# Byte-addressed view of the K/V table for the single-row loads on the sync and scalar queues

A Trainium2 kernel in raw Bass, reviewed for correctness before it was run.

## The reference

~~~python
import numpy as np
import jax
import jax.numpy as jnp
def _softmax(x, axis=-1):
    return jax.nn.softmax(x, axis=axis)
def _gelu(x):
    return jax.nn.gelu(x, approximate=True)
def _silu(x):
    return jax.nn.silu(x)
def _sigmoid(x):
    return jax.nn.sigmoid(x)
def _layernorm(x, axis=-1, eps=1e-05):
    m = jnp.mean(x, axis=axis, keepdims=True)
    v = jnp.var(x, axis=axis, keepdims=True)
    return (x - m) / jnp.sqrt(v + eps)
def _scatter_add(tgt, idx, src, axis=0):
    return tgt.at[idx].add(src)
def _segment_sum(src, seg, n):
    return jax.ops.segment_sum(src, seg, n)
kernel_name = 'mk_gnn_resnorm_d1_gnn_r8_f50dca'
def setup_inputs(seed: int=0):
    np.random.seed(seed)
    _w = jnp.asarray
    def _rec_inputs():
        import jax
        import jax.numpy as jnp
        _gk = jax.random.key(seed)
        x = -0.0001006 + 1 * jax.random.normal(jax.random.fold_in(_gk, 1), (6250, 96), jnp.float32)
        src = jax.random.randint(jax.random.fold_in(_gk, 2), (100000,), 0, 6250, jnp.int32)
        dst = jnp.minimum((6250 * jax.random.uniform(jax.random.fold_in(_gk, 3), (100000,)) ** 2.0).astype(jnp.int32), 49999)
        _o = jnp.argsort(dst, stable=True)
        src = src[_o]
        dst = dst[_o]
        edge_attr_96 = 5.93493e-05 + 1.00006 * jax.random.normal(jax.random.fold_in(_gk, 11), (100000, 96), jnp.float32)
        return (x, src, dst, edge_attr_96)
    x, src, dst, edge_attr_96 = _rec_inputs()
    def _L0_gnn_setup():
        import jax, jax.numpy as jnp
        import numpy as np
        N_NODES = 6250
        N_EDGES = 100000
        IN_DIM = 96
        NUM_HEADS = 8
        HEAD_DIM = IN_DIM // NUM_HEADS
        key = jax.random.key(seed)
        ks = jax.random.split(key, 11)
        s = 1.0 / np.sqrt(IN_DIM)
        return {'x': jax.random.normal(ks[0], (N_NODES, IN_DIM), dtype=jnp.float32), 'edge_index': jax.random.randint(ks[1], (2, N_EDGES), 0, N_NODES, dtype=jnp.int64), 'edge_attr': jax.random.normal(ks[2], (N_EDGES, IN_DIM), dtype=jnp.float32), 'Wq': jax.random.normal(ks[3], (IN_DIM, IN_DIM), dtype=jnp.float32) * s, 'bq': jax.random.normal(ks[4], (IN_DIM,), dtype=jnp.float32) * s, 'Wk': jax.random.normal(ks[5], (IN_DIM, IN_DIM), dtype=jnp.float32) * s, 'bk': jax.random.normal(ks[6], (IN_DIM,), dtype=jnp.float32) * s, 'We': jax.random.normal(ks[7], (IN_DIM, IN_DIM), dtype=jnp.float32) * s, 'be': jax.random.normal(ks[8], (IN_DIM,), dtype=jnp.float32) * s, 'Wv': jax.random.normal(ks[9], (IN_DIM, IN_DIM), dtype=jnp.float32) * s, 'bv': jax.random.normal(ks[10], (IN_DIM,), dtype=jnp.float32) * s}
    _L0_gnn_all = _L0_gnn_setup()
    _L0_gnn_in = {k: v for k, v in _L0_gnn_all.items() if k in ('Wq', 'bq', 'Wk', 'bk', 'We', 'be', 'Wv', 'bv')}
    del _L0_gnn_all
    return {'x': x, 'src': src, 'dst': dst, 'edge_attr_96': edge_attr_96, 'L0_gnn_Wq': _L0_gnn_in['Wq'], 'L0_gnn_bq': _L0_gnn_in['bq'], 'L0_gnn_Wk': _L0_gnn_in['Wk'], 'L0_gnn_bk': _L0_gnn_in['bk'], 'L0_gnn_We': _L0_gnn_in['We'], 'L0_gnn_be': _L0_gnn_in['be'], 'L0_gnn_Wv': _L0_gnn_in['Wv'], 'L0_gnn_bv': _L0_gnn_in['bv']}
def reference(x, src, dst, edge_attr_96, L0_gnn_Wq, L0_gnn_bq, L0_gnn_Wk, L0_gnn_bk, L0_gnn_We, L0_gnn_be, L0_gnn_Wv, L0_gnn_bv):
    import jax
    import jax.numpy as jnp
    def _L0_gnn_ref(x, edge_index, edge_attr, Wq, bq, Wk, bk, We, be, Wv, bv):
        import jax, jax.numpy as jnp
        import numpy as np
        N_NODES = 6250
        N_EDGES = 100000
        IN_DIM = 96
        NUM_HEADS = 8
        HEAD_DIM = IN_DIM // NUM_HEADS
        N = x.shape[0]
        H, D = (NUM_HEADS, HEAD_DIM)
        Q_h = (x @ Wq + bq).reshape(N, H, D)
        K_h = (x @ Wk + bk).reshape(N, H, D)
        V_h = (x @ Wv + bv).reshape(N, H, D)
        E = (edge_attr @ We + be).reshape(-1, H, D)
        src_idx = edge_index[0]
        dst_idx = edge_index[1]
        src = K_h[src_idx]
        dest = Q_h[dst_idx]
        score = src * dest / jnp.sqrt(jnp.asarray(D, x.dtype))
        score = score * E
        score = jnp.exp(jnp.clip(score.sum(-1, keepdims=True), -5.0, 5.0))
        msg = V_h[src_idx] * score
        wV = jax.ops.segment_sum(msg, dst_idx, num_segments=N)
        Z = jax.ops.segment_sum(score, dst_idx, num_segments=N)
        h_out = wV / (Z + 1e-06)
        return h_out.reshape(N, H * D)
    edge_index = jnp.stack([src, dst])
    x = _layernorm(x + _L0_gnn_ref(x, edge_index, edge_attr_96, L0_gnn_Wq, L0_gnn_bq, L0_gnn_Wk, L0_gnn_bk, L0_gnn_We, L0_gnn_be, L0_gnn_Wv, L0_gnn_bv), axis=-1)
    return x
_drawn_inputs = setup_inputs
def setup_inputs(seed=0):
    import zlib
    import numpy as np
    out = dict(_drawn_inputs(seed))
    spreads = {}
    factors = {}
    for name, (base, spread) in spreads.items():
        noise = np.random.default_rng([zlib.crc32(name.encode()), seed]).standard_normal(out[name].shape)
        drawn = base * np.exp(spread * noise) if base else spread * noise
        out[name] = jnp.asarray(drawn.astype(out[name].dtype))
    for name, factor in factors.items():
        out[name] = (out[name] * factor).astype(out[name].dtype)
    return out
~~~

## The kernel before

This version passed the check below.

Parts that the change does not touch are left out, as marked.

~~~python
import math
from contextlib import ExitStack
import numpy as np
import concourse.bass as bass
from concourse import mybir
F32 = mybir.dt.float32
BF16 = mybir.dt.bfloat16
I32 = mybir.dt.int32
U32 = mybir.dt.uint32
ALU = mybir.AluOpType
ACT = mybir.ActivationFunctionType
AX_X = mybir.AxisListType.X
P = 128
N_NODES, N_EDGES = 6250, 100000
HEADS, HEAD_DIM = 8, 12
DIM = HEADS * HEAD_DIM
SUMS = DIM + HEADS
EPS_Z, EPS_NORM, CLIP = 1e-6, 1e-5, 5.0
GROUP_TILES = 4
GROUP = GROUP_TILES * P
GROUPS = -(-N_EDGES // GROUP)
TILES = -(-N_EDGES // P)
EDGES_PADDED = GROUPS * GROUP
PAIRS = GROUPS // 2
QUAD = 4
QUADS = GROUPS // QUAD
WINDOW = 80
EARLY = 9
NODE_TILES = -(-N_NODES // P)
TABLE_TILES = NODE_TILES + 1
TABLE_ROWS = TABLE_TILES * P
STAGE = 10
STAGES = TABLE_TILES // STAGE
KVQ = 3 * DIM
X_PARTS = 10
X_PARTS_FROM, X_PARTS_EVERY = 16, 4
SPAN = 512
SPANS = -(-(N_NODES + 1) // SPAN)
ACC_NODES = SPANS * SPAN
FINAL_TILES = 4
STEP_NODES = FINAL_TILES * P
LAST_TILES = 3
FIRST_TILES = [*range(0, NODE_TILES - LAST_TILES, FINAL_TILES), NODE_TILES - LAST_TILES, NODE_TILES]
STEPS = len(FIRST_TILES) - 1
FINAL_RING = 3
KV_RING, EA_RING, REL_RING, QWIN_RING, PICK_RING, MSG_RING = 13, 8, 8, 8, 4, 4
QE_RING = 3
SYNC_TILES, SYNC_ROWS = ((82, 0, 4), (154, 0, 4), (190, 0, 2)), 28
SCALAR_TILES, SCALAR_ROWS = ((130, 0, 4), (190, 2, 4)), 17
ROW_GROUPS = sorted({group for group, _, _ in SYNC_TILES + SCALAR_TILES})
POOL_GROUPS = [group for group in range(GROUPS) if group not in ROW_GROUPS]
FIRST_QUAD = 1
NUMBERS, ACT_NUMBERS = 32, 24
GENERAL, WINDOWED, STREAMED = 0, 1, 2
IN_TABLES = "node numbers below N_NODES, and N_NODES where edges are padded"
IN_RANGE = "the least of node numbers below N_NODES, and of N_NODES where edges are padded"
FINISHED_AFTER = [math.ceil(N_EDGES / GROUP * math.sqrt(first * P / N_NODES) + 0.4) for first in FIRST_TILES[1:STEPS]]
TURNED, WEIGHED, SUMMED, ADDED = 2, 3, 5, 5
LAG_TRANSPOSE, LAG_DIVIDE, LAG_RSTD, LAG_SHIFT, LAG_NORMALISE = 7, 7, 8, 9, 10
STREAMED_STEPS = sum(after + LAG_NORMALISE < GROUPS + ADDED for after in FINISHED_AFTER)
def tiles_of(group):
    return min(GROUP_TILES, TILES - group * GROUP_TILES)
def edges_in(tile):
    return min(P, N_EDGES - tile * P)
def kv_slot(group):
    if group in ROW_GROUPS:
        return KV_RING + ROW_GROUPS.index(group)
    i = POOL_GROUPS.index(group)
    return KV_RING + i if i < len(ROW_GROUPS) else (i - len(ROW_GROUPS)) % KV_RING
def kv_fetched(group):
    return sum(tiles_of(g) for g in POOL_GROUPS if g <= group and kv_slot(g) == kv_slot(group))
def rows_of(tiles):
    return [(group, t * P + p) for group, first, end in tiles for t in range(first, end) for p in range(P)]
def rows_in(quad, tiles, per_quad):
    first = (quad - FIRST_QUAD) * per_quad
    return rows_of(tiles)[first:first + per_quad] if quad >= FIRST_QUAD else []
def steps_at(group, lag, streamed):
    return [s for s in range(STREAMED_STEPS) if FINISHED_AFTER[s] + lag == group] if streamed else []
def node_bank(step, streamed):
    return (FINISHED_AFTER[step] if streamed and step < STREAMED_STEPS else step) % 2
def steps_left(streamed):
    return range(STREAMED_STEPS if streamed else 0, STEPS)
def tiles_in(step):
    return FIRST_TILES[step + 1] - FIRST_TILES[step]
def stores_of(step):
    first, n = FIRST_TILES[step], tiles_in(step)
    whole = min(n, N_NODES // P - first)
    return [(0, whole, P)] * (whole > 0) + [(whole, 1, N_NODES % P)] * (whole < n)
def stores_before(step):
    return sum(len(stores_of(s)) for s in range(step % FINAL_RING, step, FINAL_RING))
def build(nc, xT, x_rows, src_cols, src_sync, src_scalar, dst_cols, dst_rows, eaT, weights, biases, ones, out):
    assert GROUPS % QUAD == 0 and TABLE_TILES % STAGE == 0 and STAGE % 2 == 0
    assert N_NODES + WINDOW <= ACC_NODES and N_NODES + P <= TABLE_ROWS + 1
    assert all(FIRST_TILES[step] == min(step * FINAL_TILES, NODE_TILES - LAST_TILES)
               for step in range(STREAMED_STEPS + 1))
    assert X_PARTS_FROM + X_PARTS * X_PARTS_EVERY < FINISHED_AFTER[0]
    assert EA_RING == REL_RING == QWIN_RING and WINDOW <= P
    assert PICK_RING > ADDED - WEIGHED and MSG_RING >= ADDED - TURNED and QE_RING > TURNED
    assert SUMS * FINAL_TILES + WINDOW <= 512 and LAG_TRANSPOSE == SUMMED + 2
    for tiles, per_quad in ((SYNC_TILES, SYNC_ROWS), (SCALAR_TILES, SCALAR_ROWS)):
        for i, (group, _) in enumerate(rows_of(tiles)):
            assert QUAD * (FIRST_QUAD + i // per_quad + 1) < group < GROUPS - 1
    assert QUAD + SYNC_ROWS <= NUMBERS and SCALAR_ROWS <= ACT_NUMBERS and len(ROW_GROUPS) < EARLY <= KV_RING - 4
    assert ROW_GROUPS[0] > EARLY + KV_RING
    assert EARLY < KV_RING and tiles_of(EARLY) == GROUP_TILES
    kv_table = nc.dram_tensor("kv_table", [TABLE_ROWS, 2 * DIM], F32).ap()
    q_table = nc.dram_tensor("q_table", [TABLE_ROWS, DIM], F32).ap()
    rel_rows_dram = nc.dram_tensor("rel_rows_dram", [GROUPS, GROUP], BF16).ap()
    base_dram = nc.dram_tensor("base_dram", [GROUPS], F32).ap()
    span_dram = nc.dram_tensor("span_dram", [GROUPS], F32).ap()
    with ExitStack() as ctx:
        def sb(name, shape, dt):
            return ctx.enter_context(nc.sbuf_tensor(name, shape, dt))
        def two_banks(name):
            return ctx.enter_context(nc.psum_tensor(name, [P, 2, 512], F32))
        def sem(name):
            return ctx.enter_context(nc.semaphore(name))
        numbers = sb("numbers", [1, QUADS, NUMBERS], I32)
        act_numbers = sb("act_numbers", [1, QUADS, ACT_NUMBERS], I32)
        kv = sb("kv", [P, KV_RING + len(ROW_GROUPS), GROUP_TILES, 2 * DIM], F32)
        spare = kv[:, EARLY:KV_RING].rearrange("p s t d -> p (s t d)")
        iota_i = spare[:, 0:SPAN].bitcast(I32)
        rows_rel = spare[0:PAIRS, SPAN:SPAN + GROUP].bitcast(BF16).rearrange("p (j e) -> p j e", j=2)
        rows_i = spare[0:PAIRS, SPAN + GROUP:SPAN + 3 * GROUP].bitcast(I32).rearrange("p (j e) -> p j e", j=2)
        iota = sb("iota", [P, SPAN], F32)
        part_i = sb("part_i", [P, 1], I32)
        neg_part = sb("neg_part", [P, 1], F32)
        ident = sb("ident", [P, P], F32)
        eps_norm = sb("eps_norm", [P, 1], F32)
        x_both = sb("x_both", [P, TABLE_ROWS], F32)
        x_t = x_both[0:DIM + 1, :]
        x_n = x_both[:, 0:TABLE_TILES * DIM].rearrange("p (t d) -> p t d", d=DIM)
        w_all = sb("w_all", [P, 4 * DIM], F32)
        w_kvq, w_kv = w_all[0:DIM + 1, 0:KVQ], w_all[0:DIM + 1, 0:2 * DIM]
        w_q, w_e = w_all[0:DIM + 1, 2 * DIM:KVQ], w_all[:, KVQ:4 * DIM]
        early_t = sb("early_t", [DIM + 1, 2, GROUP], F32)
        node_stage = sb("node_stage", [P, 2, STAGE, KVQ], F32)
        stage_row = node_stage[:].rearrange("p a t d -> p (a t d)")
        result_cols, msg_cols = 2 * FINAL_RING * FINAL_TILES * DIM, MSG_RING * GROUP_TILES * SUMS
        results = stage_row[:, 0:result_cols].rearrange(
            "p (b s t d) -> p b s t d", b=2, s=FINAL_RING, t=FINAL_TILES)
        msg = stage_row[:, result_cols:][:, 0:msg_cols].rearrange(
            "p (s t c) -> p s t c", s=MSG_RING, t=GROUP_TILES)
        pick = stage_row[:, result_cols + msg_cols:][:, 0:PICK_RING * GROUP_TILES * WINDOW].rearrange(
            "p (s t n) -> p s t n", s=PICK_RING, t=GROUP_TILES)
        h, y = results[:, 0], results[:, 1]
        src_idx = sb("src_idx", [P, GROUPS * GROUP_TILES], U32)
        dst_idx = sb("dst_idx", [P, GROUPS * GROUP_TILES], U32)
        dst_f = sb("dst_f", [P, GROUPS * GROUP_TILES], F32)
        rel_f = sb("rel_f", [P, GROUPS * GROUP_TILES], F32)
        base_all = sb("base_all", [P, GROUPS], F32)
        row_min = sb("row_min", [PAIRS, 2], F32)
        row_max = sb("row_max", [PAIRS, 2], F32)
        row_span = sb("row_span", [PAIRS, 2], F32)
        span_row = sb("span_row", [1, GROUPS], F32)
        span_max = sb("span_max", [1, 1], F32)
        least_after = sb("least_after", [1, STREAMED_STEPS], F32)
        step_end = sb("step_end", [1, STREAMED_STEPS], F32)
        room = sb("room", [1, STREAMED_STEPS], F32)
        room_min = sb("room_min", [1, 1], F32)
        fits = sb("fits", [1, 1], F32)
        streams = sb("streams", [1, 1], F32)
        path_i = sb("path_i", [1, 1], I32)
        ea = sb("ea", [P, EA_RING, GROUP], F32)
        rel_bc = sb("rel_bc", [WINDOW, REL_RING, GROUP], BF16)
        q_win = sb("q_win", [P, QWIN_RING, DIM], F32)
        distance = sb("distance", [WINDOW, 2, GROUP], BF16)
        pick_t = sb("pick_t", [P, 3, GROUP], F32)
        kq = sb("kq", [P, 2, GROUP_TILES, DIM], F32)
        e_t = sb("e_t", [DIM, 2, GROUP], F32)
        qe_t = sb("qe_t", [DIM, QE_RING, GROUP], F32)
        clipped = sb("clipped", [P, 2, GROUP_TILES, HEADS], F32)
        acc_t = sb("acc_t", [SUMS, ACC_NODES], F32)
        rows_f = acc_t[0:PAIRS, 0:2 * GROUP].rearrange("p (j e) -> p j e", j=2)
        g_src = sb("g_src", [P, GROUP_TILES], U32)
        g_dst = sb("g_dst", [P, GROUP_TILES], U32)
        g_dst_f = sb("g_dst_f", [P, GROUP_TILES], F32)
        g_q = q_win[:, 0:GROUP_TILES, :]
        g_pick = kv[:, EARLY:].rearrange("p s t d -> p (s t d)")[:, 0:GROUP_TILES * SPAN].rearrange(
            "p (t n) -> p t n", t=GROUP_TILES)
        z_inv = sb("z_inv", [P, FINAL_RING, FINAL_TILES, HEADS], F32)
        z_eps = sb("z_eps", [P, FINAL_RING, FINAL_TILES, HEADS], F32)
        stats = sb("stats", [P, FINAL_RING, FINAL_TILES, 6], F32)
        moments = sb("moments", [P, FINAL_RING, FINAL_TILES, 2], F32)
        log_var = sb("log_var", [P, FINAL_RING, FINAL_TILES], F32)
        rstd = sb("rstd", [P, FINAL_RING, FINAL_TILES], F32)
        shift = sb("shift", [P, FINAL_RING, FINAL_TILES], F32)
        ps_table = [two_banks(name) for name in ("ps_eq", "ps_eq_qe", "ps_qe_seg", "ps_last")]
        banks = [pair[:, i, :] for pair in ps_table for i in range(2)]
        ps_eq, ps_qe, ps_seg, ps_dve = banks[0:3], banks[3:5], banks[5:7], banks[7]
        ps_early_kv, ps_early_t = banks[0:4], banks[6:8]
        window_iota = ps_dve[:, 0:WINDOW]
        score = ps_dve[:, 2 * P:2 * P + 2 * GROUP_TILES * HEADS].rearrange(
            "p (b t h) -> p b t h", b=2, t=GROUP_TILES)
        weight = ps_dve[:, 3 * P:3 * P + GROUP_TILES * HEADS].rearrange("p (t h) -> p t h", t=GROUP_TILES)
        ps_node = [bank[:, WINDOW:WINDOW + FINAL_TILES * SUMS] for bank in ps_seg]
        l_x = [sem(f"l_x{i}") for i in range(STAGES)]
        l_w = sem("l_w")
        l_src_early = sem("l_src_early")
        l_src = sem("l_src")
        l_rows = sem("l_rows")
        l_numbers = sem("l_numbers")
        l_act_numbers = sem("l_act_numbers")
        l_dst = sem("l_dst")
        l_xn = sem("l_xn")
        c_xones = sem("c_xones")
        c_ones = sem("c_ones")
        c_ones_ea = sem("c_ones_ea")
        c_iota = sem("c_iota")
        c_id0 = sem("c_id0")
        c_ident = sem("c_ident")
        c_float = sem("c_float")
        c_acc = sem("c_acc")
        c_zero_w = sem("c_zero_w")
        c_zero = sem("c_zero")
        c_wq = sem("c_wq")
        c_window = sem("c_window")
        t_mm = sem("t_mm")
        t_copy = sem("t_copy")
        d_table = [sem(f"d_table{i}") for i in range(2)]
        x_tr = sem("x_tr")
        x_copy = sem("x_copy")
        x_mm = sem("x_mm")
        x_kv = sem("x_kv")
        r_chain = sem("r_chain")
        r_store = sem("r_store")
        r_rel = sem("r_rel")
        r_load = sem("r_load")
        r_cols = sem("r_cols")
        r_ready = sem("r_ready")
        e_kv = [sem(f"e_kv{i}") for i in range(KV_RING + len(ROW_GROUPS))]
        e_rows = {group: [sem(f"e_rows{group}_{t}") for t in range(GROUP_TILES)] for group in ROW_GROUPS}
        e_ea = [sem(f"e_ea{i}") for i in range(EA_RING // 2)]
        e_rel = [sem(f"e_rel{i}") for i in range(REL_RING // 2)]
        e_qwin = [sem(f"e_qwin{i}") for i in range(QWIN_RING)]
        e_dist = sem("e_dist")
        e_pt = sem("e_pt")
        e_e = sem("e_e")
        e_q = sem("e_q")
        e_kq = sem("e_kq")
        e_copy = sem("e_copy")
        e_qe = sem("e_qe")
        e_turn = sem("e_turn")
        e_sum = sem("e_sum")
        e_clip = sem("e_clip")
        e_weight = sem("e_weight")
        e_exp = sem("e_exp")
        e_msg = sem("e_msg")
        e_seg = sem("e_seg")
        e_acc = sem("e_acc")
        g_free = sem("g_free")
        g_idx = sem("g_idx")
        g_step = sem("g_step")
        g_gather = sem("g_gather")
        g_ea = sem("g_ea")
        g_e = sem("g_e")
        g_clip = sem("g_clip")
        g_exp = sem("g_exp")
        g_pk = sem("g_pk")
        g_seg = sem("g_seg")
        g_chain = sem("g_chain")
        g_acc = sem("g_acc")
        f_tr = sem("f_tr")
        f_z = sem("f_z")
        f_div = sem("f_div")
        f_hx = sem("f_hx")
        f_stats = sem("f_stats")
        f_moments = sem("f_moments")
        f_log = sem("f_log")
        f_rstd = sem("f_rstd")
        f_shift = sem("f_shift")
        f_y = sem("f_y")
        f_y_last = sem("f_y_last")
        f_out = [sem(f"f_out{i}") for i in range(FINAL_RING)]
        early_cols = EARLY * GROUP_TILES
        kv_store = kv_table.rearrange("(t p) d -> p t d", p=P)
        q_store = q_table.rearrange("(t p) d -> p t d", p=P)
        def path_of(eng):
            eng.wait_ge(r_ready, 1)
            return eng.value_load(path_i[0:1, 0:1], min_val=GENERAL, max_val=STREAMED)
        def bases_of(engine, quad):
            return nc.values_load_multi_w_load_instructions(
                numbers[0:1, quad, 0:QUAD], engines=[engine], min_val=0, max_val=N_NODES,
                skip_runtime_bounds_check_because=IN_RANGE)[1]
        def load_row(eng, group, row, number):
            t, p = divmod(row, P)
            if p == 0:
                eng.wait_ge(e_msg, ROW_GROUPS.index(group) + 1)
            eng.dma_start(kv[p:p + 1, kv_slot(group), t, :], kv_table[bass.ds(number, 1), :]
                          ).then_inc(e_rows[group][t], 16)
        def all_tables_stored(eng):
            for i in range(2):
                eng.wait_ge(d_table[i], 32 * len(range(i, STAGES, 2)))
        def by_path(eng, path, windowed, general):
            with eng.If(path == STREAMED):
                windowed(True)
            with eng.Else():
                with eng.If(path == WINDOWED):
                    windowed(False)
                with eng.Else():
                    general()
        block = ctx.enter_context(nc.Block())
        @block.sync
        def _(sp):
            sp.dma_start(src_idx[:, 0:early_cols], src_cols[:, 0:early_cols]).then_inc(l_src_early, 16)
            sp.dma_start(w_all[0:DIM, :], weights).then_inc(l_w, 16)
            for i in range(STAGES):
                cols = slice(i * STAGE * P, (i + 1) * STAGE * P)
                sp.dma_start(x_t[0:DIM, cols], xT[:, cols]).then_inc(l_x[i], 16)
                if i == 0:
                    sp.wait_ge(c_zero_w, 1)
                    sp.dma_start(w_all[DIM:DIM + 1, :], biases).then_inc(l_w, 16)
                    sp.dma_start(src_idx[:, early_cols:], src_cols[:, early_cols:]).then_inc(l_src, 16)
            sp.wait_ge(r_chain, 6)
            sp.dma_start(base_dram.rearrange("(n j) -> n j", j=2), row_min[:]).then_inc(r_store, 16)
            sp.dma_start(span_dram.rearrange("(n j) -> n j", j=2), row_span[:]).then_inc(r_store, 16)
            sp.dma_start(rel_rows_dram.rearrange("(n j) e -> n j e", j=2), rows_rel).then_inc(r_rel, 16)
            for i in range(STAGES):
                sp.wait_ge(t_copy, (i + 1) * STAGE // 2)
                sp.dma_start(kv_store[:, i * STAGE:(i + 1) * STAGE, :], node_stage[:, i % 2, :, 0:2 * DIM]
                             ).then_inc(d_table[i % 2], 16)
                sp.dma_start(q_store[:, i * STAGE:(i + 1) * STAGE, :], node_stage[:, i % 2, :, 2 * DIM:KVQ]
                             ).then_inc(d_table[i % 2], 16)
                if i == 0:
                    sp.wait_ge(r_store, 32)
                    sp.dma_start(base_all[:], base_dram.rearrange("(o n) -> o n", o=1).to_broadcast([P, GROUPS])
                                 ).then_inc(r_load, 16)
                    sp.dma_start(span_row[:], span_dram.rearrange("(o n) -> o n", o=1)).then_inc(r_load, 16)
            def load_features(group):
                slot = group % EA_RING
                sp.dma_start(ea[0:DIM, slot:slot + 2, :], eaT[:, group * GROUP:(group + 2) * GROUP]
                             ).then_inc(e_ea[slot // 2], 16)
            def load_rows(group):
                slot = group % REL_RING
                rows = rel_rows_dram[group:group + 2, :].rearrange("(o n) e -> o n e", o=1)
                sp.dma_start(rel_bc[:, slot:slot + 2, :], rows.to_broadcast([WINDOW, 2, GROUP])
                             ).then_inc(e_rel[slot // 2], 16)
            def load_window(group, base):
                sp.dma_start(q_win[0:WINDOW, group % QWIN_RING, :], q_table[bass.ds(base, WINDOW), :]
                             ).then_inc(e_qwin[group % QWIN_RING], 16)
            sp.wait_ge(l_numbers, 16)
            sp.wait_ge(r_rel, 16)
            for group in range(0, EA_RING, 2):
                load_features(group)
                load_rows(group)
            path = path_of(sp)
            def store_result(step):
                slot = step % FINAL_RING
                if step < STEPS - 1:
                    sp.wait_ge(f_y, step + 1)
                else:
                    sp.wait_ge(f_y_last, tiles_in(step))
                for tile, n, rows in stores_of(step):
                    first = (FIRST_TILES[step] + tile) * P
                    sp.dma_start(out[first:first + (n - 1) * P + rows, :].rearrange("(t p) d -> p t d", p=rows),
                                 y[0:rows, slot, tile:tile + n, :]).then_inc(f_out[slot], 16)
            def all_stored():
                for slot in range(FINAL_RING):
                    sp.wait_ge(f_out[slot], 16 * sum(len(stores_of(s)) for s in range(slot, STEPS, FINAL_RING)))
            def numbers_of(quad, n):
                return nc.values_load_multi_w_load_instructions(
                    numbers[0:1, quad, 0:n], engines=[mybir.EngineType.SP], min_val=0, max_val=N_NODES,
                    skip_runtime_bounds_check_because=IN_TABLES)[1]
            def windowed(streamed):
                all_tables_stored(sp)
                stored = 0
                sp.wait_ge(c_zero, 3)
                for quad in range(QUADS):
                    rows = rows_in(quad, SYNC_TILES, SYNC_ROWS)
                    loaded = numbers_of(quad, QUAD + len(rows))
                    for i in range(QUAD):
                        group = quad * QUAD + i
                        if group >= EA_RING and i % 2 == 0:
                            sp.wait_ge(e_dist, group + 1 - REL_RING + 1)
                            load_rows(group)
                            sp.wait_ge(e_q, group + 1 - EA_RING + 1)
                            load_features(group)
                        load_window(group, loaded[i])
                        for (row_group, row), number in [*zip(rows, loaded[QUAD:])][i::QUAD]:
                            load_row(sp, row_group, row, number)
                    while (streamed and stored < STREAMED_STEPS
                           and FINISHED_AFTER[stored] + LAG_NORMALISE < QUAD * (quad - 2)):
                        store_result(stored)
                        stored += 1
                for step in range(stored, STEPS):
                    store_result(step)
                all_stored()
            def general():
                for slot in range(EA_RING // 2):
                    sp.wait_ge(e_ea[slot], 16)
                    sp.wait_ge(e_rel[slot], 16)
                with sp.Fori(0, GROUPS) as group:
                    sp.wait_ge(g_free, group + 1)
                    sp.dma_start(ea[0:DIM, 0, 0:GROUP], eaT[:, bass.ds(group * GROUP, GROUP)]).then_inc(g_ea, 16)
                for step in range(STEPS):
                    store_result(step)
                all_stored()
            by_path(sp, path, windowed, general)
        @block.gpsimd
        def _(pool):
            nc.gpsimd.memset(ident[:], 0.0).then_inc(c_id0, 1)
            pool.wait_ge(c_id0, 1)
            nc.gpsimd.affine_select(out=ident[:], in_=ident[:], compare_op=ALU.not_equal, fill=1.0, base=0,
                                    pattern=[[-1, P]], channel_multiplier=1).then_inc(c_ident, 1)
            nc.gpsimd.iota(iota_i, pattern=[[1, SPAN]], base=0, channel_multiplier=0).then_inc(c_iota, 1)
            nc.gpsimd.iota(part_i[:], pattern=[[1, 1]], base=0, channel_multiplier=1).then_inc(c_iota, 1)
            def gather(rows, table, group, t, semaphore):
                tile = group * GROUP_TILES + t
                n = edges_in(tile)
                pool.indirect_dma_start(rows[0:n, :], None, table,
                                        bass.IndirectOffsetOnAxis(ap=src_idx[0:n, tile:tile + 1], axis=0)
                                        ).then_inc(semaphore, 16)
            pool.wait_ge(l_src_early, 16)
            for group in range(EARLY):
                for t in range(GROUP_TILES):
                    gather(kv[:, kv_slot(group), t, 0:DIM], x_rows, group, t, e_kv[kv_slot(group)])
            pool.wait_ge(l_src, 16)
            pool.wait_ge(r_rel, 16)
            all_tables_stored(pool)
            path = path_of(pool)
            def windowed(streamed):
                for i, group in enumerate(POOL_GROUPS[EARLY:], EARLY):
                    if i >= KV_RING + len(ROW_GROUPS):
                        pool.wait_ge(e_msg, POOL_GROUPS[i - KV_RING] + 1)
                    for t in range(tiles_of(group)):
                        gather(kv[:, kv_slot(group), t, :], kv_table, group, t, e_kv[kv_slot(group)])
            def general():
                pool.wait_ge(l_dst, 16)
                pool.wait_ge(x_kv, 2 * EARLY)
                with pool.Fori(0, GROUPS) as group:
                    pool.wait_ge(g_free, group + 1)
                    cols = bass.ds(group * GROUP_TILES, GROUP_TILES)
                    nc.gpsimd.tensor_copy(g_src[:], src_idx[:, cols]).then_inc(g_idx, 1)
                    nc.gpsimd.tensor_copy(g_dst[:], dst_idx[:, cols]).then_inc(g_idx, 1)
                    pool.wait_ge(g_idx, group * 2 + 2)
                    pool.sem_inc(g_step, 1)
                    for t in range(GROUP_TILES):
                        pool.indirect_dma_start(
                            kv[:, 0, t, :], None, kv_table,
                            bass.IndirectOffsetOnAxis(ap=g_src[:, t:t + 1], axis=0)).then_inc(g_gather, 16)
                        pool.indirect_dma_start(
                            g_q[:, t, :], None, q_table,
                            bass.IndirectOffsetOnAxis(ap=g_dst[:, t:t + 1], axis=0)).then_inc(g_gather, 16)
            by_path(pool, path, windowed, general)
        @block.scalar
        def _(act):
            act.dma_start(rows_i, dst_rows).then_inc(l_rows, 16)
            act.dma_start(x_t[DIM:DIM + 1, :], ones[0:1, :]).then_inc(c_xones, 16)
            act.dma_start(dst_idx[:], dst_cols).then_inc(l_dst, 16)
            act.dma_start(early_t[DIM:DIM + 1, :, :], ones[0:1, 0:2 * GROUP]).then_inc(c_ones, 16)
            nc.scalar.preload_act_table_set("natural_log_exp_and_others")
            for pair in range(TABLE_TILES // 2):
                stage, t = divmod(2 * pair, STAGE)
                if stage >= 2 and t == 0:
                    act.wait_ge(d_table[stage % 2], 32 * (stage // 2))
                act.wait_ge(t_mm, pair + 1)
                nc.scalar.copy(node_stage[:, stage % 2, t:t + 2, :], ps_table[pair % 4][:, :, 0:KVQ]
                               ).then_inc(t_copy, 1)
            def early_kv(group):
                for half in range(2):
                    act.wait_ge(x_mm, 2 * group + half + 1)
                    nc.scalar.copy(kv[:, kv_slot(group), 2 * half:2 * half + 2, :],
                                   ps_early_kv[(2 * group + half) % 4][:, 0:4 * DIM].rearrange(
                                       "p (t d) -> p t d", t=2)).then_inc(x_kv, 1)
            act.dma_start(numbers[:, :, QUAD:QUAD + SYNC_ROWS], src_sync).then_inc(l_numbers, 16)
            act.dma_start(act_numbers[:, :, 0:SCALAR_ROWS], src_scalar).then_inc(l_act_numbers, 16)
            act.wait_ge(c_zero, 3)
            act.dma_start(ea[DIM:DIM + 1, :, :], ones[0:1, 0:EA_RING * GROUP]).then_inc(c_ones_ea, 16)
            for group in range(EARLY):
                early_kv(group)
            act.wait_ge(c_float, 2)
            act.wait_ge(l_act_numbers, 16)
            path = path_of(act)
            def load_x_by_node(part):
                tiles = slice(part * TABLE_TILES // X_PARTS, (part + 1) * TABLE_TILES // X_PARTS)
                act.dma_start(x_n[:, tiles, :], x_rows.rearrange("(t p) d -> p t d", p=P)[:, tiles, :]
                              ).then_inc(l_xn, 16)
            def make_pick_t(group):
                n = tiles_of(group) * P
                slot, b = group % REL_RING, group % 2
                act.wait_ge(e_rel[slot // 2], 16 * (group // REL_RING + 1))
                if group >= 3:
                    act.wait_ge(e_q, group - 2)
                nc.scalar.activation(distance[:, b, 0:n], rel_bc[:, slot, 0:n], ACT.Abs,
                                     bias=neg_part[0:WINDOW, :]).then_inc(e_dist, 1)
                act.wait_ge(e_dist, group + 1)
                nc.scalar.activation(pick_t[0:WINDOW, group % 3, 0:n], distance[:, b, 0:n], ACT.Relu,
                                     bias=1.0, scale=-1.0).then_inc(e_pt, 1)
            def copy_features(group):
# ... lines 490 to 519 left out
            def numbers_of(quad):
                return list(nc.values_load_multi_w_load_instructions(
                    act_numbers[0:1, quad, 0:len(rows_in(quad, SCALAR_TILES, SCALAR_ROWS))],
                    engines=[mybir.EngineType.Activation], min_val=0, max_val=N_NODES,
                    skip_runtime_bounds_check_because=IN_TABLES)[1])
            def rows_at(group):
# ... lines 526 to 562 left out
        def _(dve):
# ... lines 564 to 641 left out
            def times_keys(group):
                n, slot = tiles_of(group), kv_slot(group)
                if group in ROW_GROUPS:
                    for t in range(n):
# ... lines 646 to 650 left out
                dve.wait_ge(e_turn, group + 1)
                nc.vector.tensor_tensor(kq[:, group % 2, 0:n, :], kv[:, slot, 0:n, 0:DIM],
                                        ps_qe[group % 2][:, 0:n * DIM].rearrange("p (t d) -> p t d", t=n),
                                        ALU.mult).then_inc(e_kq, 1)
# ... lines 655 to 665 left out
            def weigh_v(group):
# ... lines 667 to 669 left out
                nc.vector.tensor_tensor(
                    m[:, :, 0:DIM].rearrange("p t (h d) -> p t h d", h=HEADS),
                    kv[:, kv_slot(group), 0:n, DIM:2 * DIM].rearrange("p t (h d) -> p t h d", h=HEADS),
                    weight[:, 0:n, :].unsqueeze(3).to_broadcast([P, n, HEADS, HEAD_DIM]), ALU.mult
                ).then_inc(e_msg, 1)
            bases = {}
            def accumulate(group):
                if group % QUAD == 0:
                    bases.update(enumerate(bases_of(mybir.EngineType.DVE, group // QUAD), group))
                if group >= GROUPS - (ADDED - WEIGHED):
                    dve.wait_ge(e_acc, group)
                dve.wait_ge(e_seg, group + 1)
                window = acc_t[:, bass.ds(bases[group], WINDOW)]
                nc.vector.tensor_tensor(window, window, ps_seg[group % 2][0:SUMS, 0:WINDOW], ALU.add
                                        ).then_inc(e_acc, 1)
# ... lines 685 to 753 left out
            def general():
# ... lines 755 to 758 left out
                with dve.Fori(0, GROUPS) as group:
                    done = [0]
                    def then(instruction):
                        done[0] += 1
                        instruction.then_inc(g_chain, 1)
                        dve.wait_ge(g_chain, group * per_group + done[0])
                    cols = bass.ds(group * GROUP_TILES, GROUP_TILES)
                    then(nc.vector.tensor_copy(g_dst_f[:], dst_f[:, cols]))
                    dve.wait_ge(g_gather, group * (32 * GROUP_TILES) + 32 * GROUP_TILES)
                    then(nc.vector.tensor_tensor(kq[:, 0], g_q[:], kv[:, 0, :, 0:DIM], ALU.mult))
                    dve.wait_ge(g_e, group + 1)
                    then(nc.vector.tensor_tensor(kq[:, 1], kq[:, 0], ps_eq[0][:, 0:GROUP_TILES * DIM].rearrange(
# ... lines 771 to 776 left out
                    then(nc.vector.tensor_tensor(
                        heads(m[:, :, 0:DIM]), heads(kv[:, 0, :, DIM:2 * DIM]),
                        m[:, :, DIM:SUMS].unsqueeze(3).to_broadcast([P, GROUP_TILES, HEADS, HEAD_DIM]), ALU.mult))
                    for span in range(SPANS):
# ... lines 781 to 792 left out
        def _(pe):
# ... lines 794 to 806 left out
            def early_transpose(group):
                pe.wait_ge(e_kv[kv_slot(group)], 16 * GROUP_TILES)
                if group >= 2:
                    pe.wait_ge(x_copy, group - 1)
                for t in range(GROUP_TILES):
                    last = nc.tensor.transpose(ps_early_t[group % 2][0:DIM, t * P:(t + 1) * P],
                                               kv[:, kv_slot(group), t, 0:DIM], ident[:])
                last.then_inc(x_tr, 1)
            def early_products(group):
# ... lines 816 to 916 left out
def kernel(x, src, dst, edge_attr_96, L0_gnn_Wq, L0_gnn_bq, L0_gnn_Wk, L0_gnn_bk, L0_gnn_We, L0_gnn_be,
# ... lines 918 to 943 left out
    ap = {n: nc.dram_tensor(n, a.shape, mybir.dt.from_np(a.dtype), kind="ExternalInput").ap()
          for n, a in arrays.items()}
    out = nc.dram_tensor("out", [N_NODES, DIM], F32, kind="ExternalOutput").ap()
# ... lines 947 to 951 left out
~~~

## The change

Four groups of edges get their K/V rows through single-row DMAs from the sync and scalar queues instead of the gpsimd gathers. The change gives these loads a flat uint8 view of `kv_table`, laid out as one long row, so that each load is one contiguous run of `8 * DIM` = 768 bytes placed by a register. With a unit step in the view, the register needs no multiplication by the row length before the DMA is issued. The destination row in `kv` is seen as bytes too, so both sides keep one dtype and one size.

~~~diff
--- before.py
+++ after.py
@@ -271,8 +271,9 @@
         f_shift = sem("f_shift")
         f_y = sem("f_y")
         f_y_last = sem("f_y_last")
         f_out = [sem(f"f_out{i}") for i in range(FINAL_RING)]
+        kv_bytes = kv_table.bitcast(mybir.dt.uint8).rearrange("(o n) d -> o (n d)", o=1)
         early_cols = EARLY * GROUP_TILES
         kv_store = kv_table.rearrange("(t p) d -> p t d", p=P)
         q_store = q_table.rearrange("(t p) d -> p t d", p=P)
         def path_of(eng):
@@ -285,9 +286,9 @@
         def load_row(eng, group, row, number):
             t, p = divmod(row, P)
             if p == 0:
                 eng.wait_ge(e_msg, ROW_GROUPS.index(group) + 1)
-            eng.dma_start(kv[p:p + 1, kv_slot(group), t, :], kv_table[bass.ds(number, 1), :]
+            eng.dma_start(kv[p:p + 1, kv_slot(group), t, :].bitcast(mybir.dt.uint8), kv_bytes[:, bass.ds(number, 8 * DIM)]
                           ).then_inc(e_rows[group][t], 16)
         def all_tables_stored(eng):
             for i in range(2):
                 eng.wait_ge(d_table[i], 32 * len(range(i, STAGES, 2)))
~~~

## The check

The check is the build for the chip, then a run in the instruction-level simulator with its race detector on. The run must end, and the outputs must be finite and agree with the reference within bounds. The ways it can end:

A. it passes
B. a data race: two accesses to the same memory (SBUF, PSUM or DRAM) that nothing orders, a PSUM bank conflict among them
C. a semaphore race: a wait that different increments can meet, or an increment or clear that is not ordered with a wait and can change what the wait sees
D. deadlock or hang: instructions wait on each other for ever, whether the build finds the cycle, the simulator stops, or the run times out
E. NaN or inf turns up in an output or on the way
F. wrong values: finite, but they differ from the reference by more than the check allows
G. a read of memory that was never written or still holds another tile's data, or an access out of bounds
H. the build refuses the kernel: no space, an operand or instruction that the hardware rules do not allow, or a check of the builder such as low-precision accumulation
I. the chip stops the program with an error

## The review, before the run

**Units of the dynamic offset (least trust).** `kv_table` is `[TABLE_ROWS, 2 * DIM]` F32, which is [6400, 192], so one row is 768 bytes. `kv_bytes` is `[1, 4915200]` uint8 with a step of 1. The old source was `kv_table[bass.ds(number, 1), :]`, where the slice scaled `number` by 192 floats. The new source is `kv_bytes[:, bass.ds(number, 8 * DIM)]`, which starts at byte `number`, where row `number` starts at byte `768 * number`.

Nothing else supplies the factor. `numbers_of` still declares `max_val=N_NODES` and `IN_TABLES` ("node numbers below N_NODES"). `src_sync` and `src_scalar` are filled in code that the diff does not touch. A correctly scaled offset would reach about 4.8 million. Only number 0 fetches the right row.

**What arrives instead.** Starts lie in 0..6250, so every load reads bytes 0..7017, inside table rows 0 to 9. About three quarters of the node numbers are not multiples of 4, so their floats are assembled across word boundaries.
- At byte offset 1 or 2 the exponent comes mostly or wholly from low mantissa bytes. At offset 3 it comes from high mantissa bits.
- An all-ones exponent therefore has a chance of roughly 1/256 per value.
- `SYNC_TILES` holds 10 tiles and `SCALAR_TILES` 6, which is 2048 rows. About 1536 of them are misaligned, with 192 values each, so about 295,000 values and on the order of a thousand NaN or inf. Many others are near 1e30.

**Whether it reaches the output.** `times_keys` multiplies the K half into `kq`. The clip may or may not absorb a NaN there, but the V half has no clip. `weigh_v` multiplies V by `weight` into `msg`. The segment matmul then contracts over edges, where 0 × NaN is NaN, so one bad V value spoils its column for all 80 window nodes. `accumulate` adds that into `acc_t`, and the layer norm spreads it along each node's row.

**Whether the path runs.** Destinations follow 6250·u², so 512 edges span at most about 64 nodes on average, below `WINDOW` = 80. The windowed branch is therefore expected, and both of its forms use `load_row`. The first such group is 82.

**Ordering on `kv_table`.** On the sync queue `all_tables_stored(sp)` still precedes the loads. The scalar queue's call site is not shown and is unchanged. The bytes now read belong to the first stage's store, a part of what was already waited for. No new race is seen.

**Ordering on `kv` slots.** `eng.wait_ge(e_msg, ROW_GROUPS.index(group) + 1)` still guards reuse. The destination bytes are the same 768 in the same partition.

**Semaphores.** There is one DMA per row, each adding 16 to `e_rows[group][t]`, and 128 rows per tile give 2048 as before. No wait changes, so no deadlock is seen.

**Shapes, dtypes, build.** The destination slice `[1, 192]` F32 becomes `[1, 768]` uint8, and the source slice is `[1, 768]` uint8. No cast arises, which matters on these hardware queues: the Trainium skill's page "DMA: Bandwidth & Descriptors" ties DMA casts to the gpsimd path. Byte data may start anywhere, so alignment raises no objection and cannot expose the mistake. `(o n) d -> o (n d)` merges contiguous dims. Size-changing bitcasts already appear in `rows_rel`; on a DRAM AP the form is new here, a small risk.

**Bounds and uninitialised reads.** The largest end is 6250 + 768 = 7018, far below 4915200, so no bounds check fires. All bytes read were stored.

**Wrong but finite.** Aligned numbers give finite wrong rows. The NaN and inf from misaligned rows should be reported before any tolerance comparison.

A 2%, B 2%, C 1%, D 1%, E 81%, F 7%, G 2%, H 3%, I 1%.

Forecast: E.

## The result

The version produced NaN or inf.

~~~text
NonfiniteError: kv has 156 nan elements, 0.3173828125%
~~~

## The repair

A later version passed the same check. Against the failing version:

~~~diff
--- before.py
+++ after.py
@@ -43,18 +43,19 @@
 FIRST_TILES = [*range(0, NODE_TILES - LAST_TILES, FINAL_TILES), NODE_TILES - LAST_TILES, NODE_TILES]
 STEPS = len(FIRST_TILES) - 1
 FINAL_RING = 3
 KV_RING, EA_RING, REL_RING, QWIN_RING, PICK_RING, MSG_RING = 13, 8, 8, 8, 4, 4
 QE_RING = 3
 SYNC_TILES, SYNC_ROWS = ((82, 0, 4), (154, 0, 4), (190, 0, 2)), 28
 SCALAR_TILES, SCALAR_ROWS = ((130, 0, 4), (190, 2, 4)), 17
 ROW_GROUPS = sorted({group for group, _, _ in SYNC_TILES + SCALAR_TILES})
 POOL_GROUPS = [group for group in range(GROUPS) if group not in ROW_GROUPS]
+PACED_FROM = 32
 FIRST_QUAD = 1
 NUMBERS, ACT_NUMBERS = 32, 24
 GENERAL, WINDOWED, STREAMED = 0, 1, 2
 IN_TABLES = "node numbers below N_NODES, and N_NODES where edges are padded"
 IN_RANGE = "the least of node numbers below N_NODES, and of N_NODES where edges are padded"
 FINISHED_AFTER = [math.ceil(N_EDGES / GROUP * math.sqrt(first * P / N_NODES) + 0.4) for first in FIRST_TILES[1:STEPS]]
 TURNED, WEIGHED, SUMMED, ADDED = 2, 3, 5, 5
 LAG_TRANSPOSE, LAG_DIVIDE, LAG_RSTD, LAG_SHIFT, LAG_NORMALISE = 7, 7, 8, 9, 10
 STREAMED_STEPS = sum(after + LAG_NORMALISE < GROUPS + ADDED for after in FINISHED_AFTER)
@@ -96,18 +97,19 @@
     assert X_PARTS_FROM + X_PARTS * X_PARTS_EVERY < FINISHED_AFTER[0]
     assert EA_RING == REL_RING == QWIN_RING and WINDOW <= P
     assert PICK_RING > ADDED - WEIGHED and MSG_RING >= ADDED - TURNED and QE_RING > TURNED
     assert SUMS * FINAL_TILES + WINDOW <= 512 and LAG_TRANSPOSE == SUMMED + 2
     for tiles, per_quad in ((SYNC_TILES, SYNC_ROWS), (SCALAR_TILES, SCALAR_ROWS)):
         for i, (group, _) in enumerate(rows_of(tiles)):
             assert QUAD * (FIRST_QUAD + i // per_quad + 1) < group < GROUPS - 1
     assert QUAD + SYNC_ROWS <= NUMBERS and SCALAR_ROWS <= ACT_NUMBERS and len(ROW_GROUPS) < EARLY <= KV_RING - 4
     assert ROW_GROUPS[0] > EARLY + KV_RING
+    assert PACED_FROM >= KV_RING + len(ROW_GROUPS) and KV_RING > 2 * SUMMED
     assert EARLY < KV_RING and tiles_of(EARLY) == GROUP_TILES
     kv_table = nc.dram_tensor("kv_table", [TABLE_ROWS, 2 * DIM], F32).ap()
     q_table = nc.dram_tensor("q_table", [TABLE_ROWS, DIM], F32).ap()
     rel_rows_dram = nc.dram_tensor("rel_rows_dram", [GROUPS, GROUP], BF16).ap()
     base_dram = nc.dram_tensor("base_dram", [GROUPS], F32).ap()
     span_dram = nc.dram_tensor("span_dram", [GROUPS], F32).ap()
     with ExitStack() as ctx:
         def sb(name, shape, dt):
             return ctx.enter_context(nc.sbuf_tensor(name, shape, dt))
@@ -266,34 +268,33 @@
         f_hx = sem("f_hx")
         f_stats = sem("f_stats")
         f_moments = sem("f_moments")
         f_log = sem("f_log")
         f_rstd = sem("f_rstd")
         f_shift = sem("f_shift")
         f_y = sem("f_y")
         f_y_last = sem("f_y_last")
         f_out = [sem(f"f_out{i}") for i in range(FINAL_RING)]
-        kv_bytes = kv_table.bitcast(mybir.dt.uint8).rearrange("(o n) d -> o (n d)", o=1)
         early_cols = EARLY * GROUP_TILES
         kv_store = kv_table.rearrange("(t p) d -> p t d", p=P)
         q_store = q_table.rearrange("(t p) d -> p t d", p=P)
         def path_of(eng):
             eng.wait_ge(r_ready, 1)
             return eng.value_load(path_i[0:1, 0:1], min_val=GENERAL, max_val=STREAMED)
         def bases_of(engine, quad):
             return nc.values_load_multi_w_load_instructions(
                 numbers[0:1, quad, 0:QUAD], engines=[engine], min_val=0, max_val=N_NODES,
                 skip_runtime_bounds_check_because=IN_RANGE)[1]
         def load_row(eng, group, row, number):
             t, p = divmod(row, P)
             if p == 0:
                 eng.wait_ge(e_msg, ROW_GROUPS.index(group) + 1)
-            eng.dma_start(kv[p:p + 1, kv_slot(group), t, :].bitcast(mybir.dt.uint8), kv_bytes[:, bass.ds(number, 8 * DIM)]
+            eng.dma_start(kv[p:p + 1, kv_slot(group), t, :], kv_table[bass.ds(number, 1), :]
                           ).then_inc(e_rows[group][t], 16)
         def all_tables_stored(eng):
             for i in range(2):
                 eng.wait_ge(d_table[i], 32 * len(range(i, STAGES, 2)))
         def by_path(eng, path, windowed, general):
             with eng.If(path == STREAMED):
                 windowed(True)
             with eng.Else():
                 with eng.If(path == WINDOWED):
@@ -415,21 +416,24 @@
             for group in range(EARLY):
                 for t in range(GROUP_TILES):
                     gather(kv[:, kv_slot(group), t, 0:DIM], x_rows, group, t, e_kv[kv_slot(group)])
             pool.wait_ge(l_src, 16)
             pool.wait_ge(r_rel, 16)
             all_tables_stored(pool)
             path = path_of(pool)
             def windowed(streamed):
                 for i, group in enumerate(POOL_GROUPS[EARLY:], EARLY):
-                    if i >= KV_RING + len(ROW_GROUPS):
+                    ahead = min(group + 2, GROUPS - 1)
+                    if i >= KV_RING + len(ROW_GROUPS) and group < PACED_FROM:
                         pool.wait_ge(e_msg, POOL_GROUPS[i - KV_RING] + 1)
                     for t in range(tiles_of(group)):
+                        if group >= PACED_FROM:
+                            pool.wait_ge(*((e_seg, group - 3), (e_e, ahead + 1), (e_q, ahead + 1), (e_turn, group + 1))[t])
                         gather(kv[:, kv_slot(group), t, :], kv_table, group, t, e_kv[kv_slot(group)])
             def general():
                 pool.wait_ge(l_dst, 16)
                 pool.wait_ge(x_kv, 2 * EARLY)
                 with pool.Fori(0, GROUPS) as group:
                     pool.wait_ge(g_free, group + 1)
                     cols = bass.ds(group * GROUP_TILES, GROUP_TILES)
                     nc.gpsimd.tensor_copy(g_src[:], src_idx[:, cols]).then_inc(g_idx, 1)
                     nc.gpsimd.tensor_copy(g_dst[:], dst_idx[:, cols]).then_inc(g_idx, 1)
~~~

## Which parts matter

Each of these was run through the same check:

- only the part of the repair at lines 52 to 52 (from `FIRST_QUAD = 1`) of the failing version: produced NaN or inf, as before
- only the part of the repair at lines 290 to 290 (from `eng.dma_start(kv[p:p + 1, kv_slot(group), t, :].bitcast(mybir.dt.uint8`) of the failing version: passed the check

## Why

**The fault.** The change gave the single-row loads a flat byte view of the table and left the index as a node number:

`kv_bytes = kv_table.bitcast(mybir.dt.uint8).rearrange("(o n) d -> o (n d)", o=1)`

`kv_bytes[:, bass.ds(number, 8 * DIM)]`

The old source, `kv_table[bass.ds(number, 1), :]`, indexed an axis whose step is one row of 2 * DIM = 192 floats, or 768 bytes. The slice therefore supplied the factor 768. In the flat view the indexed axis has a step of one byte, so row n is read from byte n instead of byte 768n. Nothing else supplies the factor. `numbers_of` still declares `max_val=N_NODES`, and the diff touches neither `src_sync` nor `src_scalar`.

**How this becomes NaN.** Node numbers stay below 6250, so every load lies within the first 7018 bytes, which lie in rows 0 to 9. When n mod 4 is 1, 2 or 3, each float is put together from two neighbouring ones. In each of the three cases its exponent is seven mantissa bits of the next float plus one further bit, a sign bit for offset 1 and a mantissa bit for the other two. If those eight bits are taken as evenly spread, about 1 value in 256 has an exponent of all ones. With a nonzero mantissa that is NaN.

The message fits this. 156 elements at 0.3173828125% make 49152 = 128 * 4 * 96, the size of `kv[:, slot, 0:n, 0:DIM]` in `times_keys` for a group of four tiles. The expected count is 49152 * 3/4 / 256 = 144, against the 156 reported. So the simulator most likely objected when the vector engine read a half of `kv`, not when the DMA wrote it: one row load writes only 768 bytes.

In the code, group 82 is the first of `ROW_GROUPS`, and its keys are multiplied before its V half is weighed. The read is therefore probably the K half of group 82. The V half has the same size and the message names no group, so this is not settled.

**The repair.** Line 290 put back as `kv[p:p + 1, kv_slot(group), t, :], kv_table[bass.ds(number, 1), :]` passed the check on its own. It is a cure and not a silencing: the index again counts rows, the right row arrives, and the outputs agree with the reference. It also indicates that a windowed path ran, since the one call of `load_row` that is printed stands there; the scalar queue's call site is left out.

The rest is unrelated:
- In that run the `kv_bytes` line was still present but unused, so building the view does no harm. Removing it is tidying.
- `PACED_FROM = 32` alone failed as before. That run only defines a constant.
- The new assert and the new waits in the gpsimd gathers were not run by themselves. The run with line 290 alone passed without them, so they are not needed here.

Keeping the byte view and scaling the index, `bass.ds(number * 2 * DIM * 4, 8 * DIM)` with the product's bound at `768 * N_NODES` and the loaded number's still at `N_NODES`, should also be right. That is not run.

**Not settled:** which group and half raised the message, which of the two windowed forms was taken, and what the outputs would have been had the run gone on.

## On a chip

Yes, it should do harm on a chip, though no chip run is shown: for every number but 0 the DMA would copy 768 bytes from the wrong address, and NaN or wrong finite rows would go on through `kq` and `msg` towards `out`. Nothing shown would stop it: the address is inside `kv_table`, and the element-size rule of the Trainium skill's page "SBUF — State Buffer", which is stated for SBUF and PSUM operands, lets a 1-byte dtype start anywhere. This rests on the code and that page.

## The review in hindsight

The forecast was right. The deciding step was to ask what one unit of the dynamic index means before and after: "the slice scaled `number` by 192 floats" against "starts at byte `number`", followed by a search for any other place that could supply the factor. `numbers_of` with its unchanged `max_val=N_NODES` closed that search.

The second good step was to choose between wrong values and NaN by working out the bits. It gave a chance of about 1/256 for each misaligned value. Applied to the 49152 elements of one read, with three quarters misaligned, that gives 144, close to the 156 reported.

It also closed the bounds suspicion with numbers: 7018 against 4915200 bytes. That rightly took weight away from an out-of-bounds report.

The review also followed the NaN as far as the layer norm and asked whether the clip would absorb it, which the outcome did not need. The message names `kv`, so the checker most likely stopped at a float read of `kv`, where the clip plays no part. The letter covers NaN "on the way", so the forecast did not depend on this.

## What to carry to other kernels

When a DMA source is recast to another dtype or flattened, work out what one unit of each register-held index now moves, and find the line that supplies the lost stride. Here the index lost a factor of 768 while the two sides of the DMA still matched in shape and dtype, every byte count and semaphore count stayed the same, and the build raised no objection. A declared range that still reads `max_val=N_NODES` over an axis of 4915200 bytes, with no multiplication where the number is used, is a sign to look for. With a byte view, no alignment rule can show such an error, and misaligned floats can give NaN at a rate that can be estimated from the exponent bits.
